# Style-modulated attention across heads with a gated SiLU MLP, 4096 tokens

A Trainium2 kernel in raw Bass, and a series of changes to it. Each change is traced through the code, then its result is given.

The kernel takes 4096 tokens in `NG = 32` groups of 128, while weights and tables are prepared once or per batch. For each group the tensor engine projects the tokens, `q_T` transposes the result in 32-by-32 blocks, and the scalar and GpSimd engines split it into three bf16 parts held in q12 and q3. The DMA queue writes these parts, and then their transposes in v12 and v3, as block-diagonal matrices into BD12 and BD3, with which `scores` and `values` compute, for sixteen token pairs j per quadrant, an attention over the rows m of each pair. The vector engine sums the PSUM halves in SE, normalises and transposes back, after which the output projection, the norms, the gains and the MLP follow. Every handover between engines is ordered by a named counting semaphore.

## The inputs

The reference program's inputs, by name, type and shape:

~~~text
x: float32 [4, 1024, 512]
cond_512: float32 [4, 256]
itok_BxS_0_999: int32 [4, 1024]
itok_BxS_0_4: int32 [4, 1024]
cond_64: float32 [4, 64]
fside_Bx32_0: float32 [4, 32]
mask_BxS_ik0: int32 [4, 1024]
L0_cond_k_aff_w: float32 [512, 256]
L0_cond_k_aff_b: float32 [512]
L0_cond_k_w: float32 [512, 512]
L0_cond_k_b: float32 [512]
L0_cond_o_aff_w: float32 [512, 256]
L0_cond_o_aff_b: float32 [512]
L0_cond_o_w: float32 [512, 512]
L0_cond_o_b: float32 [512]
L1_cond_pw_g: float32 [500, 512]
L1_cond_pw_b: float32 [500, 512]
L1_cond_cp_g: float32 [5, 512]
L1_cond_cp_b: float32 [5, 512]
L1_cond_tm_g: float32 [5, 512]
L1_cond_tm_b: float32 [5, 512]
L1_cond_ms_g: float32 [3, 512]
L1_cond_ms_b: float32 [3, 512]
L1_cond_mem_W1: float32 [256, 512]
L1_cond_mem_b1: float32 [512]
L1_cond_mem_W2: float32 [512, 512]
L1_cond_mem_b2: float32 [512]
L1_cond_mem_g: float32 [512]
L1_cond_mem_be: float32 [512]
L1_cond_noi_W1: float32 [64, 512]
L1_cond_noi_b1: float32 [512]
L1_cond_noi_W2: float32 [512, 512]
L1_cond_noi_b2: float32 [512]
L1_cond_noi_g: float32 [512]
L1_cond_noi_be: float32 [512]
L1_cond_res_W1: float32 [32, 512]
L1_cond_res_b1: float32 [512]
L1_cond_res_W2: float32 [512, 512]
L1_cond_res_b2: float32 [512]
L1_cond_res_g: float32 [512]
L1_cond_res_be: float32 [512]
L1_cond_int_W1: float32 [3072, 512]
L1_cond_int_b1: float32 [512]
L1_cond_int_W2: float32 [512, 512]
L1_cond_int_b2: float32 [512]
L1_cond_int_g: float32 [512]
L1_cond_int_be: float32 [512]
L1_cond_aw: float32 [6]
~~~

## The kernel

This version passes the check below. Parts that the changes do not touch are left out, as marked.

~~~python
import numpy as np
import concourse.bass as bass
from concourse import mybir
from contextlib import ExitStack
F32 = mybir.dt.float32
F32R = mybir.dt.float32r
BF16 = mybir.dt.bfloat16
F16 = mybir.dt.float16
I32 = mybir.dt.int32
U32 = mybir.dt.uint32
ALU = mybir.AluOpType
ACT = mybir.ActivationFunctionType
AX = mybir.AxisListType
NG = 32
NT = 16
SCALE = 32.0 ** -0.5
NEG = -1.0e30
UP = 1024.0
SEMS = """
c_one c_two c_cond c_tab c_rv c_wk c_affo c_wo c_m1 c_w2m c_w2n c_w2r c_rt c_rs c_rh c_rm c_rn c_rr c_r2 c_gi c_hz c_L sty0 sty1
styl st2 wsq dmm dme dbc dmb stt mwh mwl sm wexp w6 t0 tp tA tB tq G m1 mh hs m2 h2 hn vTr vT LB Pm pa pT xc wht whs whh whx wh2
wlt wls wlh wlx wl2 ldx xhi xlo A qT qr VT S Sc Ss sub exp ET e1 e2 rd AV AVc AVs ahi alo O ld0 ld1 ld2 ld3 x1 a1 z a2 u gat xTr
# ... lines 23 to 25 left out
def rotate(uses, depth):
    uses = list(uses)
    return {u: (i % depth, uses[i - depth] if i >= depth else None) for i, u in enumerate(uses)}
def mod_of(k):
    if k == 0:
        return None
    if k < NT - 1 and (2 * k + 2) % 8 == 0:
        return (2 * k + 2) // 8, 0
    if k < NT and (2 * k) % 8 == 0:
        return 2 * k // 8, 1
    return None
# ... lines 37 to 64 left out
XP = rotate(xp_uses(), 2)
YT = rotate(y_uses(), 2)
def build(nc, A, out):
    ctx = ExitStack()
    with ctx:
        s = {n: ctx.enter_context(nc.semaphore("s_" + n)) for n in SEMS}
        used = [0]
        def at(name, shape, dt=F32, offset=None):
            size = {F32: 4, F32R: 4, I32: 4, U32: 4, BF16: 2, F16: 2}[dt]
            for n in shape[1:]:
                size *= n
            size = -(-size // 32) * 32
            if offset is None:
                offset = used[0]
                used[0] += size
            place[name] = offset
            return nc.alloc_sbuf_tensor_at(name, shape, dt, offset=base + offset)
        place = {}
        base = -(-nc.sbuf_base // 32) * 32
        ctx.enter_context(nc.sbuf_tensor("arena", [128, 53208], F32))
# ... lines 85 to 88 left out
        GT = {n: at("G" + n, [128, 512], BF16) for n in "tsh"}
        PT = at("PT", [128, 512], BF16)
# ... lines 91 to 103 left out
        WL = {}
# ... lines 105 to 113 left out
        raw |= {n: at(f"raw_{n}", [128, 4, 512], offset=place[f"W{n}l"]) for n in "2ko"}
        stg = {n: at(f"stg_{n}", [128, 4, 512], offset=place[f"W{w}h"]) for n, w in zip("abcde", ("1x", "1t", "1s", "1h", "2"))}
        ring = [at(f"ring{i}", [128, 512]) for i in range(2)]
        ytmp = [at(f"ytmp{i}", [128, 512]) for i in range(2)]
        gint = at("gint", [128, 512])
        beint = at("beint", [128, 512])
        ids = at("ids", [128, 256], I32)
        OH = [at(f"OH{i}", [128, 256], BF16) for i in range(2)]
        xraw = at("xraw", [128, 4, 128])
        xhi = at("xhi", [128, 4, 128], F32R)
        xlo = at("xlo", [128, 4, 128], F32R)
        q = at("q", [128, 512])
        q12 = at("q12", [128, 4, 32, 4, 2], BF16)
        q3 = at("q3", [128, 4, 32, 4], BF16)
        v12 = at("v12", [128, 4, 32, 4, 2], BF16)
        v3 = at("v3", [128, 4, 32, 4], BF16)
        BD12 = at("BD12", [128, 4, 128, 4, 2], BF16)
        BD3 = at("BD3", [128, 4, 128, 4], BF16)
        SE = at("SE", [128, 512])
        ET = at("ET", [128, 512])
        e12 = at("e12", [128, 512, 2], F16)
        ahi = at("ahi", [128, 4, 128], F32R)
        alo = at("alo", [128, 4, 128], F32R)
        xb = [at(f"xb{i}", [128, 512]) for i in range(4)]
        dmb = at("dmb", [128, 512])
        op = [{p: at(f"op{i}{p}", [128, 4, 256], F32R) for p in "hl"} for i in range(2)]
        zT = at("zT", [128, 4, 256])
        uT = at("uT", [128, 4, 128])
        pgb = at("pgb", [128, 1024])
        z = at("z", [128, 512])
# ... lines 144 to 146 left out
        L = {}
# ... lines 148 to 163 left out
        ps = {n: ctx.enter_context(nc.psum_tensor(n, [128, 512], F32))
              for n in ("acc0", "acc1", "tok0", "tok1", "xp0", "xp1")}
        att = ctx.enter_context(nc.psum_tensor("att", [128, 1024], F32))
        xp = [ps["xp0"], ps["xp1"]]
        tok = [ps["tok0"], ps["tok1"]]
        Pp, mlp = ps["acc0"], ps["acc1"]
        mx, den, rden = small[:, 18:34], small[:, 34:50], small[:, 50:66]
        st1, mv1, rs1 = small[:, 66:72], small[:, 72:74], small[:, 74:76]
        stB, mv2, rs2 = small[:, 76:82], small[:, 82:84], small[:, 84:86]
        st3, mv3, rs3 = small[:, 86:92], small[:, 92:94], small[:, 94:96]
        def half(g):
            return slice((g % 2) * 128, (g % 2) * 128 + 128)
        def four(t):
            return t[:, :].rearrange("p (c t) -> p c t", c=4)
        def by_head(t):
            return t[:, :].rearrange("p (g m) -> p g m", m=32)
        def diag(j, part):
            return BD12[:, j // 4, :, j % 4, part] if part < 2 else BD3[:, j // 4, :, j % 4]
        def flat(t):
            return t[:, :, :, :].rearrange("p a m j -> p (a m j)") if len(t.shape) == 4 else t[:, :, :, :, :].rearrange("p a m j t -> p (a m j t)")
        def part(t, n):
            return t[:, :, :, :, n].rearrange("p a m j -> p (a m j)")
        def words(t, n):
            return flat(t).bitcast(U32).rearrange("p (a m j) -> p a j m", a=4, j=n)
        def att_half(h, t):
            return att[:, h * 512:h * 512 + 512].rearrange("p (c t) -> p c t", t=2)[:, :, t]
        def quad(i):
            return slice(32 * i, 32 * i + 32)
        def xp_freed(use):
            n, i = use
            return {"sty": (s["styl"], i + 1), "dm": (s["dme"], i + 1), "mr": (s["dmb"], i + 1), "vT": (s["vT"], 1),
                    "a": (s["alo"], i + 1), "x": (s["oxl"], i + 1), "z": (s["zT"], i + 1), "u": (s["uT"], i + 1),
                    "t": (s["pt"], i + 1), "s": (s["ps"], i + 1), "h": (s["ph"], i + 1)}[n]
        def y_freed(use):
            n, i = use
            return {"t": (s["otl"], i + 1), "s": (s["osl"], i + 1), "h": (s["ohl"], i + 1),
                    "mod": (s["mwl"], i + 1), "sil": (s["asl"], i + 1), "w": (s["fin"], i + 1)}[n]
        def take_y(e, use):
            slot, before = YT[use]
            if before:
                e.wait_ge(*y_freed(before))
            return ytmp[slot]
        block = ctx.enter_context(nc.Block())
        @block.sync
        def _(e):
            def load_x(g):
                if g:
                    e.wait_ge(s["xlo"], g)
                e.dma_start(xraw[:, :, :], A["xT"][g]).then_inc(s["ldx"], 16)
            def load_tok(g):
                if g >= 4:
                    e.wait_ge(s[f"out{g % 4}"], 16 * (g // 4))
                e.dma_start(xb[g % 4][:, :], A["x"][g * 128:g * 128 + 128, :]).then_inc(s[f"ld{g % 4}"], 16)
            def load_ids(k):
                if k:
                    e.wait_ge(s["oh"], k)
                t = slice(k * 256, k * 256 + 256)
                for i, n in enumerate(("cid", "sid", "bid", "cid")):
                    e.dma_start(ids[quad(i), :], A[n][t].partition_broadcast(32)).then_inc(s["ids"], 16)
            def mod_load(b, l, kts):
                for kt in kts:
                    n = 8 * (b - 1) + 4 * l + kt
                    if n >= 2:
                        e.wait_ge(s["stt"], 8 + n - 1)
                    elif n == 0:
                        e.wait_ge(s["hn"], 1)
                    e.dma_start(ring[n % 2][:, :], A["ko"[l] + "_wT"][:, kt, :]).then_inc(s[f"ch{n % 2}"], 16)
            def blocks_q(g):
                if g:
                    e.wait_ge(s["AV"], 2 * g)
                else:
                    e.wait_ge(s["c_bd"], 2)
                e.wait_ge(s["qb"], 2 * g + 2)
                for i in range(4):
                    e.dma_start(BD12[quad(i), :, quad(i), :, :], q12[quad(i), :, :, :, :]).then_inc(s["bq"], 16)
                e.wait_ge(s["qr"], 2 * g + 2)
                for i in range(4):
                    e.dma_start(BD3[quad(i), :, quad(i), :], q3[quad(i), :, :, :]).then_inc(s["bq"], 16)
            def blocks_v(g):
                e.wait_ge(s["S"], 2 * g + 2)
                e.wait_ge(s["VT"], 2 * g + 2)
                for i in range(4):
                    e.dma_start(BD12[quad(i), :, quad(i), :, :], v12[quad(i), :, :, :, :]).then_inc(s["bv"], 16)
                for i in range(4):
                    e.dma_start(BD3[quad(i), :, quad(i), :], v3[quad(i), :, :, :]).then_inc(s["bv"], 16)
            def store(g):
                e.wait_ge(s["fin"], g + 1)
                e.dma_start(out[g * 128:g * 128 + 128, :], xb[g % 4][:, :]).then_inc(s[f"out{g % 4}"], 16)
            e.dma_start(condT[:, :, :], A["condT"]).then_inc(s["c_cond"], 16)
            e.dma_start(stg["e"][:, 0:2, :], A["k_affT"]).then_inc(s["c_cond"], 16)
            e.dma_start(raw["k"][:, :, :], A["k_wT"]).then_inc(s["c_wk"], 16)
            e.dma_start(stg["e"][:, 2:4, :], A["o_affT"]).then_inc(s["c_affo"], 16)
            load_x(0)
            e.dma_start(raw["o"][:, :, :], A["o_wT"]).then_inc(s["c_wo"], 16)
            load_ids(0)
            e.dma_start(stg["a"][:, :, :], A["mlp1"]).then_inc(s["c_m1"], 16)
            load_x(1)
# ... lines 261 to 311 left out
        def _(e):
            seen = []
            def mm(o, a, b, start=False):
                return e.matmul(o, a, b, start=start, stop=True, skip_group_check=True)
            def three(o, ah, al, bh, bl, start):
                mm(o, ah, bh, start)
                mm(o, ah, bl)
                return mm(o, al, bh)
            def bank(use):
                seen.append(use)
                slot, before = XP[use]
                if before:
                    e.wait_ge(*xp_freed(before))
                return xp[slot]
            def style(l):
# ... lines 327 to 331 left out
                for kt in range(4):
                    for st in range(2):
                        i = mm(o[:, kt * 4:kt * 4 + 4], stg["e"][:, 2 * l + st, kt * 128:kt * 128 + 128], condT[:, st, :], start=(kt == 0 and st == 0))
                i.then_inc(s["sty1" if l else "sty0"], 1)
            def demodulation(l, kts=range(4)):
                e.wait_ge(s["st2"], l + 1)
                o = bank(("dm", l)) if kts[0] == 0 else xp[XP["dm", l][0]]
                for kt in kts:
                    y = sq[4 * l + kt]
                    e.wait_ge(s["wsq"], 4 * l + kt + 1)
                    for ob in range(4):
                        i = mm(o[:, ob * 4:ob * 4 + 4], y[:, ob * 128:ob * 128 + 128], st2[:, l, kt, :], start=(kt == 0 and ob == 0))
                    i.then_inc(s["dmm"], 1)
            def mod_rows(b, l):
                if b == 0:
                    e.wait_ge(s["dmp"], l + 1)
                    if l == 0:
                        e.wait_ge(s["c_one"], 96)
                o = bank(("mr", 2 * b + l))
                for ob in range(4):
                    i = mm(o[:, ob * 128:ob * 128 + 128], dmT[:, l, ob * 4 + b:ob * 4 + b + 1].to_broadcast([128, 128]), ident[:, :], start=(ob == 0))
                i.then_inc(s["dbc"], 1)
            def mlp1():
                e.wait_ge(s["c_m1"], 16)
                for i, cs in enumerate(((0, 1), (2,), (3,))):
                    for kt in range(4):
                        for c in cs:
                            ins = mm(mlp[:, i * 16 + kt * 4:i * 16 + kt * 4 + 4], stg["a"][:, c, kt * 128:kt * 128 + 128], condT[:, c, :], start=(i == 0 and kt == 0 and c == 0))
                ins.then_inc(s["m1"], 1)
            def mlp2():
                e.wait_ge(s["hs"], 1)
                for i, n in enumerate("mnr"):
                    e.wait_ge(s["c_w2" + n], 16)
                    for kt in range(4):
                        ins = mm(mlp[quad(i), :], hT[:, kt, i, :], stg["bcd"[i]][:, kt, :], start=(kt == 0))
                    ins.then_inc(s["m2"], 1)
            def vec_T():
                e.wait_ge(s["hn"], 1)
                o = bank(("vT", 0))
                for c in range(4):
                    i = e.transpose(o[:, c * 128:c * 128 + 128], h2[:, c * 128:c * 128 + 128], ident[:, :])
                i.then_inc(s["vTr"], 1)
            def table_P(n):
                src, land, quarter = {"t": (raw["t"], "c_rt", 0), "h": (raw["h"], "c_rh", 0), "s": (raw["s"], "c_rs", 1),
                                      "m": (raw["x"], "c_rm", 2), "n": (stg["a"], "c_rn", 2), "r": (raw["r"], "c_rr", 2)}[n]
                e.wait_ge(s[land], 16)
                e.wait_ge(s["LB"], "tshmnr".index(n) + 1)
                for kt in range(4):
                    i = mm(Pp[quad(quarter), :], L[n][:, kt, :], src[:, kt, :], start=(n in "tsm" and kt == 0))
                i.then_inc(s["Pm"], 1)
            def proj(g):
# ... lines 383 to 388 left out
                elif g > 1 and g % 2 == 0:
                    e.wait_ge(s["qT"], g)
                elif g > 3:
                    e.wait_ge(s["w"], g - 3)
                elif g == 3:
                    e.wait_ge(s["qT"], 3)
                e.wait_ge(s["xlo"], g + 1)
                for kt in range(4):
                    three(o[:, :], xhi[:, kt, :], xlo[:, kt, :], WL["k", "h"][:, kt, :], WL["k", "l"][:, kt, :], kt == 0)
                mm(o[:, :], selT[:, 0, :], tab[:, :]).then_inc(s["A"], 1)
            def scores(g):
                if g:
                    e.wait_ge(s["AVs"], 2 * g)
                e.wait_ge(s["bq"], 128 * (g + 1))
                for j in range(16):
                    both = att[:, j * 64:j * 64 + 64].rearrange("p (m t) -> p m t", t=2)
                    q = q12[:, j // 4, :, j % 4, :]
                    mm(both, diag(j, 0), q, start=(j % 8 == 0))
                    mm(both[:, :, 0], diag(j, 0), q3[:, j // 4, :, j % 4])
                    mm(both, diag(j, 1), q)
                    i = mm(both[:, :, 0], diag(j, 2), q[:, :, 0])
                    if j % 8 == 7:
                        i.then_inc(s["S"], 1)
            def values(g):
                e.wait_ge(s["bv"], 128 * (g + 1))
                e.wait_ge(s["e2"], g + 1)
                for j in range(16):
                    c = slice(j * 32, j * 32 + 32)
                    both = att[:, j * 64:j * 64 + 64]
                    one = both.rearrange("p (m t) -> p m t", t=2)[:, :, 0]
                    r12 = e12[:, c, :].rearrange("p m t -> p (m t)")
                    mm(both, diag(j, 0), r12, start=(j % 8 == 0))
                    mm(both, diag(j, 1), r12)
                    i = mm(one, diag(j, 2), e12[:, c, 0])
                    if j % 8 == 7:
                        i.then_inc(s["AV"], 1)
            def transposed(use, src, sem):
                o = bank(use)
                for c in range(4):
                    i = e.transpose(o[:, c * 128:c * 128 + 128], src[:, c * 128:c * 128 + 128], ident[:, :])
                i.then_inc(sem, 1)
            def a_T(g):
                e.wait_ge(s["nT"], g + 1)
                transposed(("a", g), ET, s["aTr"])
            def x_T(g):
                e.wait_ge(s["x1"], g + 1)
                transposed(("x", g), xb[g % 4], s["xTr"])
            def z_T(g):
                e.wait_ge(s["z"], g + 1)
                transposed(("z", g), z, s["zTr"])
            def u_T(g):
                e.wait_ge(s["u"], g + 1)
                transposed(("u", g), pgb, s["uTr"])
            def out_proj(g):
# ... lines 443 to 450 left out
                else:
                    e.wait_ge(s["qT"], 1)
                e.wait_ge(s["alo"], g + 1)
                for kt in range(4):
                    three(tok[0][:, :], ahi[:, kt, :], alo[:, kt, :], WL["o", "h"][:, kt, :], WL["o", "l"][:, kt, :], kt == 0)
                mm(tok[0][:, :], selT[:, 1, :], tab[:, :]).then_inc(s["O"], 1)
            def gains(g, n):
                o = bank((n, g))
                if g % 2 == 0:
                    e.wait_ge(s["oh"], g // 2 + 1)
                if g == 0:
                    e.wait_ge(s["G"], "tsh".index(n) + 1)
                for c in range(4):
                    i = mm(o[:, c * 128:c * 128 + 128], GT[n][:, c * 128:c * 128 + 128], OH[(g // 2) % 2][:, half(g)], start=(c == 0))
                i.then_inc(s["G" + n], 1)
            def W1_part(k, n, pair, js=(0, 1)):
# ... lines 467 to 474 left out
                if k == 0:
                    e.wait_ge(s["wl" + n], 1)
                e.wait_ge(s["oxl" if n == "x" else f"o{n}l"], 2 * k + 2)
                for j in js:
                    m = 2 * pair + j
# ... lines 480 to 487 left out
            def W2_part(g, ms):
                o = tok[g % 2]
                e.wait_ge(s["asl"], 2 * (g // 2) + ms[0] // 2 + 1)
                for m in ms:
                    three(o[:, :], op[0]["h"][:, m, half(g)], op[0]["l"][:, m, half(g)], WL["2", "h"][:, m, :], WL["2", "l"][:, m, :], m == 0)
            def W2_first(g):
                if g < NG - 2:
                    if g % 2 == 0:
                        e.wait_ge(s["x1"], g + 3)
                    elif g + 3 < NG:
                        e.wait_ge(s["qT"], g + 4)
                elif g == NG - 2:
                    e.wait_ge(s["x1"], NG)
# ... lines 501 to 505 left out
            def W2_last(g):
                W2_part(g, (2, 3))
                mm(tok[g % 2][:, :], selT[:, 2, :], tab[:, :]).then_inc(s["W2"], 1)
            style(0)
            style(1)
# ... lines 511 to 602 left out
        def _(e):
            def square(l, kt):
                e.activation(sq[4 * l + kt], raw["ko"[l]][:, kt, :], ACT.Square).then_inc(s["wsq"], 1)
            def rows_copy(n):
                e.wait_ge(s["dbc"], n + 1)
                if n:
                    e.wait_ge(s["stt"], 4 * n)
                e.copy(dmb[:, :], xp[XP["mr", n][0]][:, :]).then_inc(s["dmb"], 1)
            def mod_hi(b, l, kts):
                n = 8 * b + 4 * l
# ... lines 613 to 617 left out
                for kt in kts:
                    e.wait_ge(s["stt"], n + kt + 1)
                    y = raw["ko"[l]][:, kt, :] if b == 0 else ytmp[YT["mod", n + kt][0]][:, :]
                    e.copy(WL["ko"[l], "h"][:, kt, :], y).then_inc(s["mwh"], 1)
            def split_x(g):
                e.wait_ge(s["ldx"], 16 * (g + 1))
                if g:
                    e.wait_ge(s["A"], g)
                e.copy(xhi[:, :, :], xraw[:, :, :]).then_inc(s["xhi"], 1)
            def q_first(g):
                e.wait_ge(s["qT"], g + 1)
                if g:
                    e.wait_ge(s["S"], 2 * g)
                    e.wait_ge(s["VT"], 2 * g - 1)
                e.copy(part(q12, 0), q[:, :]).then_inc(s["qb"], 1)
            def q_second(g):
                e.wait_ge(s["qr"], 2 * g + 1)
                e.copy(part(q12, 1), q[:, :]).then_inc(s["qb"], 1)
            def sum_part(g, of, to):
                for h in range(2):
                    e.wait_ge(s[of], 2 * g + h + 1)
                    if of == "S":
                        if h == 0 and g:
                            e.wait_ge(s["nT"], g)
                        e.copy(SE[:, h * 256:h * 256 + 256], att_half(h, 1)).then_inc(s[to], 1)
                    else:
                        e.copy(SE[:, h * 256:h * 256 + 256], att_half(h, 1)).then_inc(s[to], 1)
            def exponential(g):
                e.wait_ge(s["sub"], 2 * g + 2)
                e.activation(SE[:, :], SE[:, :], ACT.Exp, scale=SCALE).then_inc(s["exp"], 1)
            def e_first(g):
                e.wait_ge(s["ET"], 2 * g + 2)
                if g:
                    e.wait_ge(s["AV"], 2 * g)
                e.copy(e12[:, :, 0], ET[:, :]).then_inc(s["e1"], 1)
            def a_hi(g):
                e.wait_ge(s["aTr"], g + 1)
                if g:
                    e.wait_ge(s["O"], g)
                e.copy(ahi[:, :, :], four(xp[XP["a", g][0]])).then_inc(s["ahi"], 1)
            def x1_hi(g):
                e.wait_ge(s["xTr"], g + 1)
                if g > 1:
                    e.wait_ge(s["W2"], 2 * (g // 2))
                else:
                    e.wait_ge(s["xc"], 3)
                    e.wait_ge(s["Pm"], 6)
                e.copy(op[0]["h"][:, :, half(g)], four(xp[XP["x", g][0]])).then_inc(s["oxh"], 1)
            def z_copy(g):
                e.wait_ge(s["zTr"], g + 1)
                if g > 1:
                    e.wait_ge(s["ps"], g - 1)
                elif g == 0:
                    e.wait_ge(s["pT"], 1)
                e.copy(zT[:, :, half(g)], four(xp[XP["z", g][0]])).then_inc(s["zT"], 1)
            def u_copy(g):
                e.wait_ge(s["uTr"], g + 1)
                if g:
                    e.wait_ge(s["ph"], g)
                e.copy(uT[:, :, :], four(xp[XP["u", g][0]])).then_inc(s["uT"], 1)
            def prod_hi(g, n):
                k = g // 2
# ... lines 680 to 688 left out
                e.wait_ge(s["p" + n], g + 1)
                e.copy(op[slot]["h"][:, :, half(g)], four(ytmp[YT[n, g][0]])).then_inc(s[f"o{n}h"], 1)
            def silu(k, pair):
                n = 2 * k + pair
                y = take_y(e, ("sil", n))
                e.wait_ge(s["W1h"], n + 1)
                e.activation(y[:, :], ps[f"acc{pair}"][:, :], ACT.Silu).then_inc(s["sil"], 1)
                e.wait_ge(s["sil"], n + 1)
                e.wait_ge(s["W1s"], 2 * k + 2)
                e.copy(op[0]["h"][:, 2 * pair:2 * pair + 2, :].rearrange("p a b -> p (a b)"), y[:, :]).then_inc(s["ash"], 1)
            def split_hi(dst, src, sem):
                for kt in range(4):
                    i = e.copy(dst[:, kt, :], src[:, kt, :])
                i.then_inc(sem, 1)
# ... lines 703 to 720 left out
            e.wait_ge(s["t0"], 1)
            e.copy(t2[:, 0:256].bitcast(BF16), tr[:, :]).then_inc(s["tp"], 1)
            e.wait_ge(s["tA"], 1)
            e.copy(t2[:, 256:512].bitcast(BF16), tr[:, :]).then_inc(s["tp"], 1)
            for i, n in enumerate(("mem", "noi", "res")):
                e.dma_start(stg["bcd"[i]][:, :, :], A[n + "_w2"]).then_inc(s["c_w2" + "mnr"[i]], 16)
# ... lines 727 to 843 left out
        def _(e):
# ... lines 845 to 855 left out
            def demod_eps(l):
                e.wait_ge(s["dmm"], 4 * l + 4)
                e.tensor_scalar(dmv[:, l, :], xp[XP["dm", l][0]][:, 0:16], 1e-8, None, ALU.add).then_inc(s["dme"], 1)
            def mod_first(l):
# ... lines 860 to 865 left out
                for kt in range(4):
                    e.wait_ge(s["mwh"], 4 * l + kt + 1)
                    e.tensor_tensor(WL["ko"[l], "l"][:, kt, :], raw["ko"[l]][:, kt, :], WL["ko"[l], "h"][:, kt, :].bitcast(F32), ALU.subtract).then_inc(s["mwl"], 1)
            def mod_weights(b, l, kts):
                n = 8 * b + 4 * l
# ... lines 871 to 876 left out
                for kt in kts:
                    y = ytmp[YT["mod", n + kt][0]]
                    e.wait_ge(s["mwh"], n + kt + 1)
                    e.tensor_tensor(WL["ko"[l], "l"][:, kt, :], y[:, :], WL["ko"[l], "h"][:, kt, :].bitcast(F32), ALU.subtract).then_inc(s["mwl"], 1)
            def split3(n, src, dst):
                p1, p2 = t2[:, 0:256].bitcast(BF16), t2[:, 256:512].bitcast(BF16)
                e.wait_ge(s["tp"], 2 * n + 1)
                e.tensor_tensor(src, src, p1, ALU.subtract).then_inc(s["tA"], 1)
                e.tensor_scalar(t1[:, :], p1, cst[:, 1:2], None, ALU.mult).then_inc(s["tB"], 1)
                e.wait_ge(s["tp"], 2 * n + 2)
                e.tensor_tensor(src, src, p2, ALU.subtract).then_inc(s["tB"], 1)
                e.wait_ge(s["tB"], 3 * n + 1)
                e.scalar_tensor_tensor(out=t1[:, :], in0=p2, scalar=cst[:, 2:3], in1=t1[:, :], op0=ALU.mult, op1=ALU.add).then_inc(s["tB"], 1)
                e.wait_ge(s["tB"], 3 * n + 3)
                e.scalar_tensor_tensor(out=dst, in0=src, scalar=cst[:, 3:4], in1=t1[:, :], op0=ALU.mult, op1=ALU.add).then_inc(s["pT" if n else "tq"], 1)
            def weights_softmax():
                e.wait_ge(s["c_one"], 96)
                e.tensor_reduce(small[:, 1:2], aw[:, :], axis=AX.X, op=ALU.max).then_inc(s["sm"], 1)
                e.memset(w7[:, 6:8], 1.0)
                e.wait_ge(s["sm"], 1)
                e.tensor_scalar(aw[:, :], aw[:, :], small[:, 1:2], None, ALU.subtract).then_inc(s["sm"], 1)
                e.wait_ge(s["wexp"], 1)
                e.tensor_reduce(small[:, 2:3], aw[:, :], axis=AX.X, op=ALU.add).then_inc(s["sm"], 1)
                e.wait_ge(s["sm"], 3)
                e.reciprocal(small[:, 3:4], small[:, 2:3]).then_inc(s["sm"], 1)
                e.wait_ge(s["sm"], 4)
                e.tensor_scalar(w7[:, 0:6], aw[:, :], small[:, 3:4], None, ALU.mult).then_inc(s["w6"], 1)
            def tables():
# ... lines 905 to 907 left out
                e.wait_ge(s["sm"], 5)
                e.tensor_reduce(small[:, 12:13], small[:, 4:11], axis=AX.X, op=ALU.add).then_inc(s["sm"], 1)
                e.wait_ge(s["sm"], 6)
                e.wait_ge(s["c_tab"], 16)
# ... lines 912 to 916 left out
            def hidden_add():
                e.wait_ge(s["m1"], 1)
                e.wait_ge(s["c_one"], 96)
                e.wait_ge(s["c_hz"], 1)
                e.tensor_tensor(hT[:, :, :, 0:4].rearrange("p k i b -> p i k b"), mlp[:, 0:48].rearrange("p (i k b) -> p i k b", i=3, k=4),
                                b1T[:, :, :].unsqueeze(3).to_broadcast([128, 3, 4, 4]), ALU.add).then_inc(s["mh"], 1)
            def vectors():
                e.wait_ge(s["m2"], 3)
                e.wait_ge(s["c_rv"], 64)
                r = slice(0, 96)
                e.tensor_tensor(h2[r, :], mlp[r, :], rv[0][r, :], ALU.add).then_inc(s["h2"], 1)
                bs, mv = small[r, 66:72], small[r, 72:74]
                e.wait_ge(s["h2"], 1)
# ... lines 930 to 932 left out
                e.wait_ge(s["lnB"], 2)
                e.tensor_scalar(h2[r, :], h2[r, :], mv[:, 0:1], small[r, 75:76], ALU.subtract, ALU.mult).then_inc(s["h2"], 1)
                e.wait_ge(s["h2"], 3)
                e.tensor_tensor(h2[r, :], h2[r, :], rv[1][r, :], ALU.mult).then_inc(s["h2"], 1)
                e.wait_ge(s["h2"], 4)
                e.tensor_tensor(h2[r, :], h2[r, :], rv[2][r, :], ALU.add).then_inc(s["hn"], 1)
            def table_rows(n):
                if n == "t":
# ... lines 941 to 949 left out
            def split_lo(dst, src, hi, sem):
                for kt in range(4):
                    i = e.tensor_tensor(dst[:, kt, :], src[:, kt, :], hi[:, kt, :].bitcast(F32), ALU.subtract)
                i.then_inc(sem, 1)
# ... lines 954 to 965 left out
                for kt in range(4):
                    i = e.scalar_tensor_tensor(out=raw["x"][:, kt, :], in0=raw["r"][:, kt, :], scalar=w7[:, 4:5], in1=raw["x"][:, kt, :], op0=ALU.mult, op1=ALU.add)
                i.then_inc(s["xc"], 1)
            def table_P():
                e.wait_ge(s["Pm"], 6)
                e.wait_ge(s["c_rv"], 64)
                e.tensor_tensor(rp[0:96, :], rp[0:96, :], Pp[0:96, :], ALU.add).then_inc(s["pa"], 1)
                split3(1, rp[:, :], PT[:, :])
            def q_T(g):
                e.wait_ge(s["A"], g + 1)
                if g:
                    e.wait_ge(s["qr"], 2 * g)
                e.transpose(q[:, :].rearrange("p (a t h j) -> p h a j t", a=4, t=2, h=16), tok[1 if g else 0][:, :].rearrange("p (h t) -> p h t", h=16)).then_inc(s["qT"], 1)
            def v_T(g):
                if g:
                    e.wait_ge(s["bv"], 128 * g)
                e.wait_ge(s["qb"], 2 * g + 2)
                e.transpose(words(v12, 4), words(q12, 4)).then_inc(s["VT"], 1)
                e.wait_ge(s["qr"], 2 * g + 2)
                e.transpose(words(v3, 2), words(q3, 2)).then_inc(s["VT"], 1)
            def score_sum(g):
                e.wait_ge(s["Sc"], 2 * g + 2)
                for t in range(2):
                    c = SE[:, :].rearrange("p (k t m) -> p k t m", t=2, m=16)[:, :, t, :]
                    a = att[:, :].rearrange("p (k t m u) -> p k t m u", t=2, m=16, u=2)[:, :, t, :, 0]
                    e.scalar_tensor_tensor(out=c, in0=a, scalar=cst[:, 16 + t:17 + t], in1=c, op0=ALU.add, op1=ALU.add).then_inc(s["Ss"], 1)
            def less_max(g):
                e.wait_ge(s["Ss"], 2 * g + 2)
                e.tensor_reduce(mx, by_head(SE), axis=AX.X, op=ALU.max).then_inc(s["sub"], 1)
                e.wait_ge(s["sub"], 2 * g + 1)
                e.tensor_tensor(by_head(SE), by_head(SE), mx.unsqueeze(2).to_broadcast([128, 16, 32]), ALU.subtract).then_inc(s["sub"], 1)
            def e_T(g):
                e.wait_ge(s["exp"], g + 1)
                e.tensor_reduce(den, by_head(SE), axis=AX.X, op=ALU.add).then_inc(s["rd"], 1)
                e.wait_ge(s["rd"], 2 * g + 1)
                e.reciprocal(rden, den).then_inc(s["rd"], 1)
                e.wait_ge(s["rd"], 2 * g + 2)
                e.scalar_tensor_tensor(out=by_head(SE), in0=by_head(SE), scalar=UP, in1=rden.unsqueeze(2).to_broadcast([128, 16, 32]), op0=ALU.mult, op1=ALU.mult).then_inc(s["ET"], 1)
                e.wait_ge(s["ET"], 2 * g + 1)
                e.transpose(ET[:, :], SE[:, :]).then_inc(s["ET"], 1)
            def e_second(g):
                e.wait_ge(s["e1"], g + 1)
                e.tensor_tensor(e12[:, :, 1], ET[:, :], e12[:, :, 0], ALU.subtract).then_inc(s["e2"], 1)
            def a_sum(g):
                for h in range(2):
                    c = SE[:, h * 256:h * 256 + 256]
                    e.wait_ge(s["AVc"], 2 * g + h + 1)
                    e.tensor_tensor(c, att_half(h, 0), c, ALU.add).then_inc(s["AVs"], 1)
                e.wait_ge(s["AVs"], 2 * g + 2)
                e.transpose(ET[:, :], SE[:, :].rearrange("p (t h) -> p h t", h=16)).then_inc(s["nT"], 1)
            def a_lo(g):
                e.wait_ge(s["ahi"], g + 1)
                e.tensor_tensor(alo[:, :, :], four(xp[XP["a", g][0]]), ahi[:, :, :].bitcast(F32), ALU.subtract).then_inc(s["alo"], 1)
            def x_one(g):
                xs = xb[g % 4]
                e.wait_ge(s["O"], g + 1)
                e.wait_ge(s[f"ld{g % 4}"], 16 * (g // 4 + 1))
                e.tensor_tensor(xs[:, :], tok[0][:, :], xs[:, :], ALU.add).then_inc(s["x1"], 1)
                e.wait_ge(s["x1"], g + 1)
                e.bn_stats(st1, xs[:, :]).then_inc(s["a1"], 1)
                e.wait_ge(s["a1"], 2 * g + 1)
                e.bn_aggr(mv1, st1).then_inc(s["a1"], 1)
            def z_make(g):
                e.wait_ge(s["r1"], 2 * g + 2)
                if g:
                    e.wait_ge(s["zTr"], g)
                    e.wait_ge(s["v"], 2 * g - 1)
                e.tensor_scalar(z[:, :], xb[g % 4][:, :], mv1[:, 0:1], rs1[:, 1:2], ALU.subtract, ALU.mult).then_inc(s["z"], 1)
            def v_stats(g):
                e.wait_ge(s["v"], 2 * g + 2)
                e.bn_stats(stB, pgb[:, 0:512]).then_inc(s["a2"], 1)
                e.wait_ge(s["a2"], 2 * g + 1)
                e.bn_aggr(mv2, stB).then_inc(s["a2"], 1)
            def u_make(g):
                pg = pgb[:, 0:512]
                e.wait_ge(s["r2"], 2 * g + 2)
                e.tensor_scalar(pg, pg, mv2[:, 0:1], rs2[:, 1:2], ALU.subtract, ALU.mult).then_inc(s["u"], 1)
            def x1_lo(g):
                e.wait_ge(s["oxh"], g + 1)
                e.tensor_tensor(op[0]["l"][:, :, half(g)], four(xp[XP["x", g][0]]), op[0]["h"][:, :, half(g)].bitcast(F32), ALU.subtract).then_inc(s["oxl"], 1)
            def one_hot(k):
                e.wait_ge(s["ids"], 64 * (k + 1))
                if k > 1:
                    e.wait_ge(s["W1x"], 2 * k - 2)
                    e.wait_ge(s["Gh"], 2 * k - 2)
                e.tensor_scalar(OH[k % 2][:, :], ids[:, :], cst[:, 0:1], None, ALU.is_equal).then_inc(s["oh"], 1)
            def product(g, n):
                y = take_y(e, (n, g))
                src, ready = (uT[:, :, :], s["uT"]) if n == "h" else (zT[:, :, half(g)], s["zT"])
                e.wait_ge(s["G" + n], g + 1)
                e.wait_ge(ready, g + 1)
                e.tensor_tensor(four(y), src, four(xp[XP[n, g][0]]), ALU.mult).then_inc(s["p" + n], 1)
            def silu_lo(k, pair):
                n = 2 * k + pair
                c = slice(2 * pair, 2 * pair + 2)
                e.wait_ge(s["ash"], n + 1)
                e.tensor_tensor(op[0]["l"][:, c, :].rearrange("p a b -> p (a b)"), ytmp[YT["sil", n][0]][:, :],
                                op[0]["h"][:, c, :].rearrange("p a b -> p (a b)").bitcast(F32), ALU.subtract).then_inc(s["asl"], 1)
            def last_norm(g):
                o = tok[g % 2]
# ... lines 1066 to 1071 left out
                if g == 0:
                    e.wait_ge(s["c_gi"], 32)
                e.scalar_tensor_tensor(out=y[:, :], in0=o[:, :], scalar=mv3[:, 0:1], in1=gint[:, :], op0=ALU.subtract, op1=ALU.mult).then_inc(s["w"], 1)
            def finish(g):
                xs = xb[g % 4]
                e.wait_ge(s["w"], g + 1)
                e.wait_ge(s["r3"], 2 * g + 2)
                e.wait_ge(s["xbe"], g + 1)
                e.scalar_tensor_tensor(out=xs[:, :], in0=ytmp[YT["w", g][0]][:, :], scalar=rs3[:, 1:2], in1=xs[:, :], op0=ALU.mult, op1=ALU.add).then_inc(s["fin"], 1)
            e.memset(h2[:, :], 0.0)
            e.memset(hT[:, :, :, :], 0.0).then_inc(s["c_hz"], 1)
# ... lines 1083 to 1198 left out
        def _(e):
            def root(rs, mv, ready, g, done):
                e.wait_ge(ready, 2 * g + 2)
                e.tensor_tensor(rs[:, 0:1], mv[:, 1:2], eps5, ALU.add).then_inc(done, 1)
                e.wait_ge(done, 2 * g + 1)
                e.tensor_tensor(rs[:, 1:2], rs[:, 0:1], mh, ALU.pow).then_inc(done, 1)
            def root1(g):
                root(rs1, mv1, s["a1"], g, s["r1"])
            def root2(g):
                root(rs2, mv2, s["a2"], g, s["r2"])
            def root3(g):
                if g:
                    e.wait_ge(s["fin"], g)
                root(rs3, mv3, s["a3"], g, s["r3"])
            def demod(l):
                e.wait_ge(s["dme"], l + 1)
                e.tensor_tensor(dmT[:, l, :], dmv[:, l, :], mh.to_broadcast([128, 16]), ALU.pow).then_inc(s["dmp"], 1)
            def x_lo(g):
                e.wait_ge(s["xhi"], g + 1)
                e.tensor_tensor(xlo[:, :, :], xraw[:, :, :], xhi[:, :, :].bitcast(F32), ALU.subtract).then_inc(s["xlo"], 1)
            def q_rest(g):
                e.wait_ge(s["qb"], 2 * g + 1)
                e.tensor_tensor(q[:, :], q[:, :], part(q12, 0), ALU.subtract).then_inc(s["qr"], 1)
            def q_third(g):
                e.wait_ge(s["qb"], 2 * g + 2)
                if g:
                    e.wait_ge(s["VT"], 2 * g)
                e.tensor_tensor(flat(q3), q[:, :], part(q12, 1), ALU.subtract).then_inc(s["qr"], 1)
            def gather(g):
                if g:
                    e.wait_ge(s["uTr"], g)
                else:
                    e.wait_ge(s["c_two"], 32)
                off = bass.IndirectOffsetOnAxis(ap=pidx[:, g:g + 1].bitcast(U32), axis=0)
                e.indirect_dma_start(pgb[:, :], None, A["pw"], off).then_inc(s["gat"], 16)
            def affine(g):
                pg, pb = pgb[:, 0:512], pgb[:, 512:1024]
                e.wait_ge(s["z"], g + 1)
                e.wait_ge(s["gat"], 16 * (g + 1))
                e.tensor_tensor(pg, z[:, :], pg, ALU.mult).then_inc(s["v"], 1)
                e.wait_ge(s["v"], 2 * g + 1)
                e.tensor_tensor(pg, pg, pb, ALU.add).then_inc(s["v"], 1)
            def add_be(g):
                xs = xb[g % 4]
                e.wait_ge(s["xTr"], g + 1)
                e.wait_ge(s["z"], g + 1)
                if g == 0:
                    e.wait_ge(s["c_gi"], 32)
                e.tensor_tensor(xs[:, :], xs[:, :], beint[:, :], ALU.add).then_inc(s["xbe"], 1)
            def prod_lo(g, n):
                slot = 0 if n == "s" else 1
                e.wait_ge(s[f"o{n}h"], g + 1)
                e.tensor_tensor(op[slot]["l"][:, :, half(g)], four(ytmp[YT[n, g][0]]), op[slot]["h"][:, :, half(g)].bitcast(F32), ALU.subtract).then_inc(s[f"o{n}l"], 1)
            def split_lo(dst, src, hi, sem):
                for kt in range(4):
                    i = e.tensor_tensor(dst[:, kt, :], src[:, kt, :], hi[:, kt, :].bitcast(F32), ALU.subtract)
                i.then_inc(sem, 1)
            e.memset(flat(BD12).bitcast(U32), 0).then_inc(s["c_bd"], 1)
            e.memset(flat(BD3).bitcast(U32), 0).then_inc(s["c_bd"], 1)
            for n in "tshmnr":
                i = e.memset(L[n][:, :, :], 0.0)
# ... lines 1260 to 1270 left out
            e.wait_ge(s["lnA"], 1)
            e.tensor_tensor(small[0:96, 74:75], small[0:96, 73:74], eps5[0:96, :], ALU.add).then_inc(s["lnB"], 1)
            e.wait_ge(s["lnB"], 1)
            e.tensor_tensor(small[0:96, 75:76], small[0:96, 74:75], mh[0:96, :], ALU.pow).then_inc(s["lnB"], 1)
# ... lines 1275 to 1327 left out
def kernel(**inp):
# ... lines 1329 to 1338 left out
    def blocks(w):
        n = w.shape[0]
        m = -(-n // 128)
        o = np.zeros((m * 128, w.shape[1]), w.dtype)
        o[:n] = w
        return c(o.reshape(m, 128, w.shape[1]).transpose(1, 0, 2))
# ... lines 1345 to 1353 left out
    def rows(*placed, times=3):
        o = np.zeros((128, 512), np.float32)
        for r, a in placed:
            a = a.reshape(-1, 512)
            for j in range(times):
                o[r + 8 * j:r + 8 * j + len(a)] = a
        return o
    arr["rows_t"] = rows((0, L1("tm_g")), (5, L0("k_b")), (6, L0("o_b")), (7, L1("int_b2")), (32, L1("ms_g")), (96, L1("cp_g")))
    arr["rows_p"] = rows((64, np.tile(L1("int_b1"), (4, 1))))
    arr["rows_v"] = np.stack([rows(*[(32 * i, np.tile(L1(n + t), (4, 1))) for i, n in enumerate(("mem", "noi", "res"))], times=1)
# ... lines 1364 to 1400 left out
    A = {n: nc.dram_tensor("in_" + n, a.shape, mybir.dt.from_np(a.dtype), kind="ExternalInput").ap() for n, a in arr.items()}
    out = nc.dram_tensor("out", (4096, 512), F32, kind="ExternalOutput").ap()
# ... lines 1403 to 1406 left out
~~~

## The check

Each version is built for the chip and then run in the instruction-level simulator with its race detector on. The run must end, and the outputs must be finite and agree with the reference within bounds. A version can fail by a data race (a PSUM bank conflict among them), a semaphore race, a deadlock, NaN or inf, wrong values, a read of memory that it has not written, or a refusal by the build. The simulator fills memory that was never written with NaN and refuses most reads of bytes that still belong to an earlier tile.

## Change 1, to the kernel above

~~~diff
--- before.py
+++ after.py
@@ -123,11 +123,11 @@
         xhi = at("xhi", [128, 4, 128], F32R)
         xlo = at("xlo", [128, 4, 128], F32R)
         q = at("q", [128, 512])
-        q12 = at("q12", [128, 4, 32, 4, 2], BF16)
+        q12 = at("q12", [128, 8, 32, 2, 2], BF16)
         q3 = at("q3", [128, 4, 32, 4], BF16)
-        v12 = at("v12", [128, 4, 32, 4, 2], BF16)
+        v12 = at("v12", [128, 8, 32, 2, 2], BF16)
         v3 = at("v3", [128, 4, 32, 4], BF16)
-        BD12 = at("BD12", [128, 4, 128, 4, 2], BF16)
+        BD12 = at("BD12", [128, 8, 128, 2, 2], BF16)
         BD3 = at("BD3", [128, 4, 128, 4], BF16)
         SE = at("SE", [128, 512])
         ET = at("ET", [128, 512])
@@ -178,13 +178,13 @@
         def by_head(t):
             return t[:, :].rearrange("p (g m) -> p g m", m=32)
         def diag(j, part):
-            return BD12[:, j // 4, :, j % 4, part] if part < 2 else BD3[:, j // 4, :, j % 4]
+            return BD12[:, j // 2, :, j % 2, part] if part < 2 else BD3[:, j // 4, :, j % 4]
         def flat(t):
             return t[:, :, :, :].rearrange("p a m j -> p (a m j)") if len(t.shape) == 4 else t[:, :, :, :, :].rearrange("p a m j t -> p (a m j t)")
         def part(t, n):
             return t[:, :, :, :, n].rearrange("p a m j -> p (a m j)")
-        def words(t, n):
-            return flat(t).bitcast(U32).rearrange("p (a m j) -> p a j m", a=4, j=n)
+        def words(t):
+            return flat(t).bitcast(U32).rearrange("p (a m j) -> p a j m", m=32, j=2)
         def att_half(h, t):
             return att[:, h * 512:h * 512 + 512].rearrange("p (c t) -> p c t", t=2)[:, :, t]
         def quad(i):
@@ -402,7 +402,7 @@
                 e.wait_ge(s["bq"], 128 * (g + 1))
                 for j in range(16):
                     both = att[:, j * 64:j * 64 + 64].rearrange("p (m t) -> p m t", t=2)
-                    q = q12[:, j // 4, :, j % 4, :]
+                    q = q12[:, j // 2, :, j % 2, :]
                     mm(both, diag(j, 0), q, start=(j % 8 == 0))
                     mm(both[:, :, 0], diag(j, 0), q3[:, j // 4, :, j % 4])
                     mm(both, diag(j, 1), q)
@@ -975,14 +975,14 @@
                 e.wait_ge(s["A"], g + 1)
                 if g:
                     e.wait_ge(s["qr"], 2 * g)
-                e.transpose(q[:, :].rearrange("p (a t h j) -> p h a j t", a=4, t=2, h=16), tok[1 if g else 0][:, :].rearrange("p (h t) -> p h t", h=16)).then_inc(s["qT"], 1)
+                e.transpose(q[:, :].rearrange("p (a t h j) -> p h a j t", a=8, t=2, h=16), tok[1 if g else 0][:, :].rearrange("p (h t) -> p h t", h=16)).then_inc(s["qT"], 1)
             def v_T(g):
                 if g:
                     e.wait_ge(s["bv"], 128 * g)
                 e.wait_ge(s["qb"], 2 * g + 2)
-                e.transpose(words(v12, 4), words(q12, 4)).then_inc(s["VT"], 1)
+                e.transpose(words(v12), words(q12)).then_inc(s["VT"], 1)
                 e.wait_ge(s["qr"], 2 * g + 2)
-                e.transpose(words(v3, 2), words(q3, 2)).then_inc(s["VT"], 1)
+                e.transpose(words(v3), words(q3)).then_inc(s["VT"], 1)
             def score_sum(g):
                 e.wait_ge(s["Sc"], 2 * g + 2)
                 for t in range(2):
~~~

The change reshapes q12, v12 and BD12 from four groups of four to eight groups of two, and adapts q_T, diag, words and scores, while q3, v3 and BD3 keep their shapes. Two things are to be checked: whether q_T writes q in the order in which q12 is filled and read, and whether q3 and BD3 supply, to the accuracy required, the third part belonging to each j.

`q_T` feeds 32 columns of `tok` per h, so token r of a quadrant goes to step r of the view's `a j t`, with r = 4a + 2j + t. In q that element lies at 64a + 32t + 2h + j, which is 64a + 2m + j for m = 16t + h. `part(q12, n)` flattens the 8 by 32 by 2 shape to the same index, and `q12[:, j // 2, :, j % 2, :]` picks pair j. `words(q12)` makes 8 by 2 blocks of 32 m, so v12 agrees.

`flat(q3)` carries q's flat index into 4 by 32 by 4. Index 2, which is m = 1 of pair 0, becomes m = 0 of j = 2, and v3 and BD3 keep that order. The thirds are misplaced, but all 512 are written.

Two bf16 roundings, of 2^-8 each, leave at most 2^-16 of q. In `scores` the thirds enter two products, so misplacing them moves a score by at most 2^-14 of 32 times the largest q squared, the most that a score can reach before `SCALE`. Apart from the factor `UP`, `values` moves through v3 by at most 2^-15 of the largest q. Both stay inside the check's bounds.

Verdict: it passes the check.

Result: the version passed the check.

## Change 2, on top of change 1

~~~diff
--- before.py
+++ after.py
@@ -1223,7 +1223,8 @@
                 e.wait_ge(s["qb"], 2 * g + 2)
                 if g:
                     e.wait_ge(s["VT"], 2 * g)
-                e.tensor_tensor(flat(q3), q[:, :], part(q12, 1), ALU.subtract).then_inc(s["qr"], 1)
+                e.tensor_tensor(flat(q3).rearrange("p (n c j) -> p c n j", c=2, j=2), q[:, :].rearrange("p (c n j) -> p c n j", c=2, j=2),
+                                part(q12, 1).rearrange("p (c n j) -> p c n j", c=2, j=2), ALU.subtract).then_inc(s["qr"], 1)
             def gather(g):
                 if g:
                     e.wait_ge(s["uTr"], g)
~~~

The change makes q_third write q3 through a permuted view, with q and the second part of q12 read in matching views. Two things are to be checked: whether both inputs of the subtraction name the same element of q at every step, and whether the resulting order of q3 agrees, to the accuracy required, with the indices that scores, v_T and diag use.

`q[:, :].rearrange("p (c n j) -> p c n j", c=2, j=2)` walks index 256c + 2n + j with 128 n, and `part(q12, 1)`, flattened to 512 elements, is split by the same pattern. `q_second` filled that part from q by flat index, so every step subtracts the second part of the same element. The output index 4n + 2c + j meets each of the 512 positions once, so q3 is fully written.

Index 64a + 2m + j, with eight a, gives c = a // 4 and n = 32(a % 4) + m. The third therefore lies at group a % 4, row m, column 2(a // 4) + j. `scores` reads `q3[:, j // 4, :, j % 4]`, which for j = 2 is pair 8; only j = 0, 1, 14 and 15 get their own. `words` and `diag` carry this order into BD3.

The misplaced values are at most 2^-16 of q, what two bf16 roundings of 2^-8 each leave. Two products in `scores` together shift by at most 2^-14 of 32 times the largest q squared, and `values`, apart from the factor `UP`, by at most 2^-15 of the largest q through v3, inside the check's bounds.

Verdict: it passes the check.

Result: the version passed the check.

## Change 3, on top of change 1

~~~diff
--- before.py
+++ after.py
@@ -123,12 +123,12 @@
         xhi = at("xhi", [128, 4, 128], F32R)
         xlo = at("xlo", [128, 4, 128], F32R)
         q = at("q", [128, 512])
-        q12 = at("q12", [128, 8, 32, 2, 2], BF16)
-        q3 = at("q3", [128, 4, 32, 4], BF16)
-        v12 = at("v12", [128, 8, 32, 2, 2], BF16)
-        v3 = at("v3", [128, 4, 32, 4], BF16)
-        BD12 = at("BD12", [128, 8, 128, 2, 2], BF16)
-        BD3 = at("BD3", [128, 4, 128, 4], BF16)
+        q12 = at("q12", [128, 32, 16, 2], BF16)
+        q3 = at("q3", [128, 32, 16], BF16)
+        v12 = at("v12", [128, 32, 16, 2], BF16)
+        v3 = at("v3", [128, 32, 16], BF16)
+        BD12 = at("BD12", [128, 128, 16, 2], BF16)
+        BD3 = at("BD3", [128, 128, 16], BF16)
         SE = at("SE", [128, 512])
         ET = at("ET", [128, 512])
         e12 = at("e12", [128, 512, 2], F16)
@@ -178,13 +178,17 @@
         def by_head(t):
             return t[:, :].rearrange("p (g m) -> p g m", m=32)
         def diag(j, part):
-            return BD12[:, j // 2, :, j % 2, part] if part < 2 else BD3[:, j // 4, :, j % 4]
+            return BD12[:, :, j, part] if part < 2 else BD3[:, :, j]
         def flat(t):
-            return t[:, :, :, :].rearrange("p a m j -> p (a m j)") if len(t.shape) == 4 else t[:, :, :, :, :].rearrange("p a m j t -> p (a m j t)")
+            return t[:, :, :].rearrange("p m j -> p (m j)") if len(t.shape) == 3 else t[:, :, :, :].rearrange("p m j t -> p (m j t)")
         def part(t, n):
-            return t[:, :, :, :, n].rearrange("p a m j -> p (a m j)")
+            return t[:, :, :, n].rearrange("p m j -> p (m j)")
         def words(t):
-            return flat(t).bitcast(U32).rearrange("p (a m j) -> p a j m", m=32, j=2)
+            return flat(t).bitcast(U32).rearrange("p (m j) -> p j m", j=16)
+        def heads_first(t, h):
+            return t[:, :].rearrange("p (m k) -> p k m", k=32)[:, 16 * h:16 * h + 16, :]
+        def att_tm(h, t):
+            return att_half(h, t).rearrange("p (k m) -> p k m", m=16)
         def att_half(h, t):
             return att[:, h * 512:h * 512 + 512].rearrange("p (c t) -> p c t", t=2)[:, :, t]
         def quad(i):
@@ -235,17 +239,17 @@
                     e.wait_ge(s["c_bd"], 2)
                 e.wait_ge(s["qb"], 2 * g + 2)
                 for i in range(4):
-                    e.dma_start(BD12[quad(i), :, quad(i), :, :], q12[quad(i), :, :, :, :]).then_inc(s["bq"], 16)
+                    e.dma_start(BD12[quad(i), quad(i), :, :], q12[quad(i), :, :, :]).then_inc(s["bq"], 16)
                 e.wait_ge(s["qr"], 2 * g + 2)
                 for i in range(4):
-                    e.dma_start(BD3[quad(i), :, quad(i), :], q3[quad(i), :, :, :]).then_inc(s["bq"], 16)
+                    e.dma_start(BD3[quad(i), quad(i), :], q3[quad(i), :, :]).then_inc(s["bq"], 16)
             def blocks_v(g):
                 e.wait_ge(s["S"], 2 * g + 2)
                 e.wait_ge(s["VT"], 2 * g + 2)
                 for i in range(4):
-                    e.dma_start(BD12[quad(i), :, quad(i), :, :], v12[quad(i), :, :, :, :]).then_inc(s["bv"], 16)
+                    e.dma_start(BD12[quad(i), quad(i), :, :], v12[quad(i), :, :, :]).then_inc(s["bv"], 16)
                 for i in range(4):
-                    e.dma_start(BD3[quad(i), :, quad(i), :], v3[quad(i), :, :, :]).then_inc(s["bv"], 16)
+                    e.dma_start(BD3[quad(i), quad(i), :], v3[quad(i), :, :]).then_inc(s["bv"], 16)
             def store(g):
                 e.wait_ge(s["fin"], g + 1)
                 e.dma_start(out[g * 128:g * 128 + 128, :], xb[g % 4][:, :]).then_inc(s[f"out{g % 4}"], 16)
@@ -402,11 +406,10 @@
                 e.wait_ge(s["bq"], 128 * (g + 1))
                 for j in range(16):
                     both = att[:, j * 64:j * 64 + 64].rearrange("p (m t) -> p m t", t=2)
-                    q = q12[:, j // 2, :, j % 2, :]
-                    mm(both, diag(j, 0), q, start=(j % 8 == 0))
-                    mm(both[:, :, 0], diag(j, 0), q3[:, j // 4, :, j % 4])
-                    mm(both, diag(j, 1), q)
-                    i = mm(both[:, :, 0], diag(j, 2), q[:, :, 0])
+                    mm(both, diag(j, 0), q12[:, :, j, :], start=(j % 8 == 0))
+                    mm(both[:, :, 0], diag(j, 0), q3[:, :, j])
+                    mm(both, diag(j, 1), q12[:, :, j, :])
+                    i = mm(both[:, :, 0], diag(j, 2), q12[:, :, j, 0])
                     if j % 8 == 7:
                         i.then_inc(s["S"], 1)
             def values(g):
@@ -641,7 +644,7 @@
                             e.wait_ge(s["nT"], g)
                         e.copy(SE[:, h * 256:h * 256 + 256], att_half(h, 1)).then_inc(s[to], 1)
                     else:
-                        e.copy(SE[:, h * 256:h * 256 + 256], att_half(h, 1)).then_inc(s[to], 1)
+                        e.copy(heads_first(SE, h), att_tm(h, 1)).then_inc(s[to], 1)
             def exponential(g):
                 e.wait_ge(s["sub"], 2 * g + 2)
                 e.activation(SE[:, :], SE[:, :], ACT.Exp, scale=SCALE).then_inc(s["exp"], 1)
@@ -975,14 +978,14 @@
                 e.wait_ge(s["A"], g + 1)
                 if g:
                     e.wait_ge(s["qr"], 2 * g)
-                e.transpose(q[:, :].rearrange("p (a t h j) -> p h a j t", a=8, t=2, h=16), tok[1 if g else 0][:, :].rearrange("p (h t) -> p h t", h=16)).then_inc(s["qT"], 1)
+                e.transpose(q[:, :].rearrange("p (t h j) -> p h j t", t=2, h=16), tok[1 if g else 0][:, :].rearrange("p (h t) -> p h t", h=16)).then_inc(s["qT"], 1)
             def v_T(g):
                 if g:
                     e.wait_ge(s["bv"], 128 * g)
                 e.wait_ge(s["qb"], 2 * g + 2)
                 e.transpose(words(v12), words(q12)).then_inc(s["VT"], 1)
                 e.wait_ge(s["qr"], 2 * g + 2)
-                e.transpose(words(v3), words(q3)).then_inc(s["VT"], 1)
+                e.transpose(v3[:, :, :].rearrange("p m j -> p j m"), q3[:, :, :].rearrange("p m j -> p j m")).then_inc(s["VT"], 1)
             def score_sum(g):
                 e.wait_ge(s["Sc"], 2 * g + 2)
                 for t in range(2):
~~~

The change drops the group dimension from q12, q3, v12, v3, BD12 and BD3, adapts their users, and has sum_part copy the AV sums into SE through heads_first. Two things are to be checked: whether the bf16 transpose from q3 to v3 matches the U32 transpose of q12, and whether a_sum, after each AVc wait, finds in SE the finished elements that belong to its att_half columns.

`words(q12)` views 512 words as j, m with m stepping 16 words; the v3 line views 512 bf16 elements as j, m with m stepping 16 elements. Each gives sixteen 32-by-32 blocks, one per j, so v3 and v12 hold the same m, channel and j. The first place holds.

`heads_first(SE, h)` names columns 32m + k, with m from 0 to 15 and k from 16h to 16h + 15. The copy for h = 1 thus writes columns 16 to 31, 48 to 63 and so on, 128 of them below 256. `a_sum` keeps `c = SE[:, h * 256:h * 256 + 256]`: at AVc 2g + 1 the vector engine reads and writes columns 0 to 255. The scalar engine's second copy waits only for AV at 2g + 2, counted by the tensor engine; nothing makes it wait for AVs. In group 0 both engines write these columns unordered, a data race.

`a_sum` also adds `att_half` column 16k + m to SE column 16k + m, while its partner lies at 32m + k. That shows only when outputs are compared, so the race is met first.

Verdict: it fails with a data race.

Result: the version failed with a data race.

~~~text
RaceCondition: Single-core race (core 0)
WRITE(SE_113) without proper synchronization with prior op WRITE(SE_113) which is DVE instruction #67, but this WRITE is only synchronized with DVE instructions through #57.
Prior Instruction I-13084 : DVE TensorTensor wait:S[s_AVc]>=1 out=[dt.float32@SE_113_set:[[512, 128], [1, 256]]] in=[dt.float32@att_set:[[1024, 128], [2, 256]], dt.float32@SE_113_set:[[512, 128], [1, 256]]] op=AluOpType.add  update:S[s_AVs]++1
Current Instruction I-11287 : ACT TensorCopy wait:S[s_AV]>=2 out=[dt.float32@SE_113_set+16:[[512, 128], [1, 16], [32, 16]]] in=[dt.float32@att_set+513:[[1024, 128], [2, 256]]]  update:S[s_AVc]++1
~~~

## Change 4, on top of change 2

~~~diff
--- before.py
+++ after.py
@@ -177,8 +177,10 @@
             return t[:, :].rearrange("p (c t) -> p c t", c=4)
         def by_head(t):
             return t[:, :].rearrange("p (g m) -> p g m", m=32)
+        def third(t, j):
+            return t[:, j // 2 % 4, :, 2 * (j // 8) + j % 2]
         def diag(j, part):
-            return BD12[:, j // 2, :, j % 2, part] if part < 2 else BD3[:, j // 4, :, j % 4]
+            return BD12[:, j // 2, :, j % 2, part] if part < 2 else third(BD3, j)
         def flat(t):
             return t[:, :, :, :].rearrange("p a m j -> p (a m j)") if len(t.shape) == 4 else t[:, :, :, :, :].rearrange("p a m j t -> p (a m j t)")
         def part(t, n):
@@ -404,7 +406,7 @@
                     both = att[:, j * 64:j * 64 + 64].rearrange("p (m t) -> p m t", t=2)
                     q = q12[:, j // 2, :, j % 2, :]
                     mm(both, diag(j, 0), q, start=(j % 8 == 0))
-                    mm(both[:, :, 0], diag(j, 0), q3[:, j // 4, :, j % 4])
+                    mm(both[:, :, 0], diag(j, 0), third(q3, j))
                     mm(both, diag(j, 1), q)
                     i = mm(both[:, :, 0], diag(j, 2), q[:, :, 0])
                     if j % 8 == 7:
~~~

The change adds third, an index function for the third-part buffers, and uses it for q3 in scores and for BD3 in diag. Two things are to be checked: whether third(q3, j) names the elements that q_third stores for the j of q12, and whether v_T and blocks_v keep that order, so that third(BD3, j) serves values as well as scores.

`q_T` with a=8 puts pair j, row m at q index 64(j // 2) + 2m + j % 2, and `q_third` reads index 256c + 2n + i and writes 4n + 2c + i, where i is the view's last index. Here c is j // 8, n is 32(j // 2 % 4) + m, and i is j % 2. In the 4 by 32 by 4 shape of q3 the result is group j // 2 % 4, row m, column 2(j // 8) + j % 2. `third` returns `t[:, j // 2 % 4, :, 2 * (j // 8) + j % 2]`, the same place for all sixteen j; j = 9, for example, gives group 0, column 3.

`words(q3)` sees 256 words as four groups, 32 m and two word columns, and the transpose exchanges m with the channel inside a quadrant. Group and column stay, because each word holds two neighbouring columns unsplit. `blocks_q` and `blocks_v` copy all four groups and all four columns into the diagonal quadrant of BD3. `third(BD3, j)` therefore gives a 128-column slice of pair j, from q3 in `scores` and from v3 in `values`, beside the BD12 slice of the same j.

Verdict: it passes the check.

Result: the version passed the check.

## Change 5, to the kernel above

~~~diff
--- before.py
+++ after.py
@@ -975,7 +975,7 @@
                 e.wait_ge(s["A"], g + 1)
                 if g:
                     e.wait_ge(s["qr"], 2 * g)
-                e.transpose(q[:, :].rearrange("p (a t h j) -> p h a j t", a=4, t=2, h=16), tok[1 if g else 0][:, :].rearrange("p (h t) -> p h t", h=16)).then_inc(s["qT"], 1)
+                e.transpose(q[:, :].rearrange("p (t h j) -> p h j t", t=2, h=16), tok[1 if g else 0][:, :].rearrange("p (h t) -> p h t", h=16)).then_inc(s["qT"], 1)
             def v_T(g):
                 if g:
                     e.wait_ge(s["bv"], 128 * g)
~~~

The change makes q_T write q in the order t, h, j with sixteen j, in place of four groups a of four j. Two things are to be checked: whether the transpose's output view still takes one 32-by-32 block per h, and whether the flat copies from q into q12 and q3 put each element where scores and words expect its j and m.

The new output view `p h j t` has sixteen h outside and sixteen j times two t inside, 32 elements per h. The input view gives 32 columns per h, and the Trainium skill's page "VectorE: DVE Perf Modes" states that the vector transpose works in 32-by-32 blocks. Each h thus remains one block, and token r = 2j + t lands on its step.

In q that element now lies at 256t + 16h + j. `part(q12, 0)` and `flat(q3)` keep four groups, 32 rows and four columns, with index 128a + 4m + j. Flat index 4 is written for h = 0, j = 4, t = 0, which is token 8, head 0; q12 holds it as a = 0, m = 1, j = 0. `scores` then takes it as the second row of pair 0, beside token 0 at m = 0. Within a partition the mask in `score_sum` differs only between columns 0 to 15 and 16 to 31 of a pair, so it cannot separate the two.

Softmax mixes tokens 0, 8, 16 and 24. `a_sum` reads SE column 16r + h, so the result for token 8, head 0 goes to token 0, head 1. The outputs are wrong.

Verdict: it gives wrong values.

Result: the version gave wrong values.

~~~text
output 0 (4, 1024, 512): relative error 6.990e-01 (under 2e-2 is asked for); farthest at (0, 803, 256): 14.996647834777832 for -4.658210754394531
~~~

## Change 6, on top of change 2

~~~diff
--- before.py
+++ after.py
@@ -177,8 +177,10 @@
             return t[:, :].rearrange("p (c t) -> p c t", c=4)
         def by_head(t):
             return t[:, :].rearrange("p (g m) -> p g m", m=32)
+        def third(t, j):
+            return t[:, j // 2 % 4, :, 2 * (j // 8) + j % 2]
         def diag(j, part):
-            return BD12[:, j // 2, :, j % 2, part] if part < 2 else BD3[:, j // 4, :, j % 4]
+            return BD12[:, j // 2, :, j % 2, part] if part < 2 else third(BD3, j)
         def flat(t):
             return t[:, :, :, :].rearrange("p a m j -> p (a m j)") if len(t.shape) == 4 else t[:, :, :, :, :].rearrange("p a m j t -> p (a m j t)")
         def part(t, n):
@@ -404,7 +406,7 @@
                     both = att[:, j * 64:j * 64 + 64].rearrange("p (m t) -> p m t", t=2)
                     q = q12[:, j // 2, :, j % 2, :]
                     mm(both, diag(j, 0), q, start=(j % 8 == 0))
-                    mm(both[:, :, 0], diag(j, 0), q3[:, j // 4, :, j % 4])
+                    mm(both[:, :, 0], diag(j, 0), third(q3, j))
                     mm(both, diag(j, 1), q)
                     i = mm(both[:, :, 0], diag(j, 2), q[:, :, 0])
                     if j % 8 == 7:
@@ -975,7 +977,7 @@
                 e.wait_ge(s["A"], g + 1)
                 if g:
                     e.wait_ge(s["qr"], 2 * g)
-                e.transpose(q[:, :].rearrange("p (a t h j) -> p h a j t", a=8, t=2, h=16), tok[1 if g else 0][:, :].rearrange("p (h t) -> p h t", h=16)).then_inc(s["qT"], 1)
+                e.transpose(q[:, :].rearrange("p (a t h j) -> p h a j t", a=4, t=2, h=16), tok[1 if g else 0][:, :].rearrange("p (h t) -> p h t", h=16)).then_inc(s["qT"], 1)
             def v_T(g):
                 if g:
                     e.wait_ge(s["bv"], 128 * g)
~~~

The change reads q3 and BD3 through a new index function third, and makes q_T write q with four groups a in place of eight. Two things are to be checked: whether third names the elements that q_third stores for each j, and whether q's order, copied flat into q12, agrees with the eight groups of two by which scores and diag index q12 and BD12.

`third` returns group j // 2 % 4, column 2(j // 8) + j % 2. `q_third` moves flat index 256c + 2n + i to 4n + 2c + i, and q12's slice for j has flat indices 64(j // 2) + 2m + j % 2. These go to group j // 2 % 4, row m, column 2(j // 8) + j % 2. So the third stands beside the first two parts of the same elements, whatever q holds there.

`q_T` with a=4 writes token r = 8a + 2j + t, head h, to index 128a + 64t + 4h + j. `part(q12, 0)` copies by flat index into 8 by 32 by 2. Index 2 was written for a = 0, t = 0, h = 0, j = 2, which is token 4, head 0, and q12 holds it as group 0, m = 1, column 0. `scores` takes that slice as row 1 of pair 0, beside token 0, head 0 at m = 0.

Rows 0 to 15 of pair 0 are heads 0 to 7 of tokens 0 and 4, interleaved, under one half of the mask, so softmax mixes two tokens. `a_sum` sends SE column 1 to token 0, head 1. The outputs are wrong.

Verdict: it gives wrong values.

Result: the version gave wrong values.

~~~text
output 0 (4, 1024, 512): relative error 6.937e-01 (under 2e-2 is asked for); farthest at (3, 467, 433): 8.925103187561035 for -11.721923828125
~~~

## Change 7, to the kernel above

~~~diff
--- before.py
+++ after.py
@@ -1223,7 +1223,8 @@
                 e.wait_ge(s["qb"], 2 * g + 2)
                 if g:
                     e.wait_ge(s["VT"], 2 * g)
-                e.tensor_tensor(flat(q3), q[:, :], part(q12, 1), ALU.subtract).then_inc(s["qr"], 1)
+                e.tensor_tensor(flat(q3).rearrange("p (n c j) -> p c n j", c=2, j=2), q[:, :].rearrange("p (c n j) -> p c n j", c=2, j=2),
+                                part(q12, 1).rearrange("p (c n j) -> p c n j", c=2, j=2), ALU.subtract).then_inc(s["qr"], 1)
             def gather(g):
                 if g:
                     e.wait_ge(s["uTr"], g)
~~~

The change makes q_third write q3 through a permuted view and read q and the second part of q12 in matching views, with q12 and q3 still in four groups of four. Two things are to be checked: whether the three views cover q3, q and q12 completely and alike, and whether q3's new order agrees, to the accuracy required, with the indices of scores, v_T and diag.

The inputs are read at flat index 256c + 2n + j with two c, 128 n and two j: q directly, and `part(q12, 1)` through the same pattern over its 512 elements. `q_second` filled that part by the same flat index, so the subtraction pairs each element with its own second part. The output index 4n + 2c + j takes every value from 0 to 511 once, so no element of q3 stays unwritten.

q index 128a + 4m + j is copied flat into q12, and `scores` reads it as pair 4a + j. In q3, flat index 2, pair 2 at m = 0, moves to position 4, which `scores` reads as m = 1 of j = 0. Index 256, pair 8, moves to position 2, read as j = 2. `words` and `diag` carry this order on to v3 and BD3.

The misplaced elements are the remainders after two bf16 roundings of 2^-8 each, at most 2^-16 of q. Two products of `scores` together shift by at most 2^-14 of 32 times the largest q squared, and `values`, apart from the factor `UP`, by at most 2^-15 of the largest q through v3. The leading parts keep their places, and the shift stays inside the check's bounds.

Verdict: it passes the check.

Result: the version passed the check.
